# A change to a kernel

A Trainium2 kernel in raw Bass. Each change is traced through the code before it is run; then its result is given, and at the end why.

## The inputs

The reference program's inputs, by name, type and shape:

~~~text
x: float32 [4, 1024, 256]
ctx_1024: float32 [4, 77, 256]
L0_xattn_W: float32 [256, 256]
L0_xattn_b: float32 [256]
L0_ffn_w_router: float32 [256, 8]
L0_ffn_w1: float32 [8, 256, 1024]
L0_ffn_b1: float32 [8, 1024]
L0_ffn_w2: float32 [8, 1024, 256]
L0_ffn_b2: float32 [8, 256]
L1_xattn_Wk: float32 [256, 256]
L1_xattn_Wv: float32 [256, 256]
L1_xattn_bv: float32 [256]
L1_xattn_Wq: float32 [256, 256]
L1_xattn_bq: float32 [256]
L1_xattn_Wo: float32 [256, 256]
L1_xattn_bo: float32 [256]
L1_ffn_w_gate: float32 [1024, 256]
L1_ffn_w_up: float32 [1024, 256]
L1_ffn_w_down: float32 [256, 1024]
~~~

## The kernel

This version passes the check below. Parts that the changes do not touch are left out, as marked.

~~~python
from contextlib import ExitStack
import concourse.bass as bass
from concourse import mybir
ALU = mybir.AluOpType
ACT = mybir.ActivationFunctionType
AX = mybir.AxisListType
F32 = mybir.dt.float32
F16 = mybir.dt.float16
BF16 = mybir.dt.bfloat16
I32 = mybir.dt.int32
U32 = mybir.dt.uint32
P = 128
B, S, D = 4, 1024, 256
M = 77
E, TOP, H = 8, 2, 1024
KD, KH = D // P, H // P
# ... lines 17 to 23 stand in the diff
LN_EPS = 1e-5
Q_EPS = 1e-5
STAGES = 4
MAGIC = 1.5 * 2.0 ** 23
class Order:
    def __init__(self, eng, sem):
        self.eng, self.sem, self.n = eng, sem, 0
    def did(self, instruction):
        self.n += 1
        instruction.then_inc(self.sem, 1)
    def sync(self):
        if self.n:
            self.eng.wait_ge(self.sem, self.n)
    def clear(self):
        self.sync()
        self.eng.sem_clear(self.sem)
        self.n = 0
def build(nc, x, ctx_in, w0, b0, wr, w1, b1, w2, b2, wk, wv, bv, wq, bq, wo, bo, wg, wu, wd, out):
    x_rows = x.rearrange("b s d -> (b s) d")
    out_rows = out.rearrange("b s d -> (b s) d")
    x1_rows = nc.dram_tensor("x1_rows", (TOK, D), F32, kind="Internal").ap()
    sent = nc.dram_tensor("sent", (E * REGION, 2 * D), F16, kind="Internal").ap()
    made = nc.dram_tensor("made", (NBLK * BLK, D), F32, kind="Internal").ap()
    with ExitStack() as keep:
        def sb(name, shape, dt, stack=keep):
            return stack.enter_context(nc.sbuf_tensor(name, shape, dt))
        def sem(name):
            return keep.enter_context(nc.semaphore(name))
        def pair(name):
            return [sem(f"{name}{s}") for s in range(ST)]
        def pair_sb(name, shape, dt, stack):
            return [sb(f"{name}{s}", shape, dt, stack) for s in range(ST)]
        ps = keep.enter_context(nc.psum_tensor("ps", [P, 8, 512], F32))
        ident = sb("ident", [P, P], F32)
        ident16 = sb("ident16", [P, P], F16)
# ... lines 59 to 61 left out
        before = sb("before", [P, P], BF16)
# ... lines 63 to 65 left out
        ctx_sb = sb("ctx_sb", [M, B, D], F32)
        g0 = sb("g0", [P, KD, B * M], F32)
        c0 = sb("c0", [1, B * M], F32)
        g1 = sb("g1", [P, KD, B * M], F32)
        c1 = sb("c1", [1, B * M], F32)
        vo = sb("vo", [M, B, D], F32)
# ... lines 72 to 77 left out
        block_expert = sb("block_expert", [1, NBLK + 1], I32)
        block_row = sb("block_row", [1, NBLK + 1], I32)
        pad_row = sb("pad_row", [1, E], I32)
        bnum = sb("bnum", [1, NBLK + 1], F32)
# ... lines 82 to 86 left out
        w1h = sb("w1h", [P, E * KD, H], F16, s12)
        w1l = sb("w1l", [P, E * KD, H], F16, s12)
        w2h = sb("w2h", [P, E * KH, D], F16, s12)
        w2l = sb("w2l", [P, E * KH, D], F16, s12)
# ... lines 91 to 102 left out
        ctxT = sb("ctxT", [P, KD, B * M], F32, s0)
        eoT = sb("eoT", [P, KD, B * M], F32, s0)
        kpT = sb("kpT", [P, KD, B * M], F32, s0)
        vpT = sb("vpT", [P, KD, B * M], F32, s0)
        s0.close()
        s1 = ExitStack()
        xa = pair_sb("xa", [P, TJ, D], F32, s1)
        xn = pair_sb("xn", [P, TJ, D], F32, s1)
        xT = pair_sb("xT", [P, KD, TJ * P], F32, s1)
        pr = pair_sb("pr", [P, TJ, M], F32, s1)
        prT = pair_sb("prT", [M, TJ * P], F32, s1)
        rows = pair_sb("rows", [P, TJ, 2 * D], F16, s1)
        stage = [sb(f"stage{n}", [P, 1024], F32, s1) for n in range(STAGES)]
        stat = pair_sb("stat", [P, TJ, 6], F32, s1)
        mv = pair_sb("mv", [P, TJ, 2], F32, s1)
        nt = pair_sb("nt", [P, 5, TJ], F32, s1)
        nmax = pair_sb("nmax", [P, TJ], F32, s1)
        esum = pair_sb("esum", [P, TJ], F32, s1)
        rinv = pair_sb("rinv", [P, TJ], F32, s1)
        pe_ = pair_sb("pe_", [P, TJ, E], F32, s1)
        top = pair_sb("top", [P, TJ, E], F32, s1)
        topi = pair_sb("topi", [P, TJ, E], U32, s1)
        ex2 = pair_sb("ex2", [P, TJ * TOP], F32, s1)
        hot = pair_sb("hot", [P, TJ * TOP, E], F32, s1)
        picks = pair_sb("picks", [P, TJ, E], BF16, s1)
        pri = pair_sb("pri", [P, TJ, E], BF16, s1)
# ... lines 129 to 141 stand in the diff
        yhot = sb("yhot", [P, TILES * TOP, E], F32, st)
        ybase = sb("ybase", [P, TILES * TOP], F32, st)
        bcmp = sb("bcmp", [1, NBLK + 1, E], F32, st)
        bcnt = sb("bcnt", [1, NBLK + 1, E], F32, st)
        bexp = sb("bexp", [1, NBLK + 1], F32, st)
# ... lines 147 to 158 stand in the diff
        s3 = ExitStack()
        gy = sb("gy", [P, TJ * TOP, D], F32, s3)
        y_idx = sb("y_idx", [P, TJ * TOP], U32, s3)
        y_wt = sb("y_wt", [P, TJ * TOP], F32, s3)
        xe = pair_sb("xe", [P, TJ, D], F32, s3)
        wgT = sb("wgT", [P, KD, H], BF16, s3)
        wuT = sb("wuT", [P, KD, H], BF16, s3)
        wdT = sb("wdT", [P, KH, D], BF16, s3)
        xc = pair_sb("xc", [P, TJ, D], F32, s3)
        xn3 = pair_sb("xn3", [P, TJ, D], F32, s3)
        xT3 = pair_sb("xT3", [P, KD, TJ * P], F32, s3)
        pr3 = pair_sb("pr3", [P, TJ, M], F32, s3)
        prT3 = pair_sb("prT3", [M, TJ * P], F32, s3)
        stat3 = pair_sb("stat3", [P, TJ, 6], F32, s3)
        mv3 = pair_sb("mv3", [P, TJ, 2], F32, s3)
        nt3 = pair_sb("nt3", [P, 5, TJ], F32, s3)
        nmax3 = pair_sb("nmax3", [P, TJ], F32, s3)
        esum3 = pair_sb("esum3", [P, TJ], F32, s3)
        rinv3 = pair_sb("rinv3", [P, TJ], F32, s3)
# ... lines 178 to 182 left out
        relu = [sb(f"relu{n}", [P, H], F32, s3) for n in range(2)]
        hh = pair_sb("hh", [P, H], F32, s3)
        hr = pair_sb("hr", [P, H], F32, s3)
        hq = pair_sb("hq", [P, H], BF16, s3)
        hqT = pair_sb("hqT", [P, KH, P], BF16, s3)
# ... lines 188 to 205 left out
        bx_in, bxT_mm, bxT_made = sem("bx_in"), sem("bxT_mm"), sem("bxT_made")
        hid_mm, hid_made, hid_split = sem("hid_mm"), sem("hid_made"), sem("hid_split")
        b2_in, by_mm, by_made, by_out = sem("b2_in"), sem("by_mm"), sem("by_made"), sem("by_out")
# ... lines 209 to 212 left out
        y_in, pool_order3 = sem("y_in"), sem("pool_order3")
        x1_in, x2_made, ln3_guess, ln3_rstd, ln3, xT3_mm, xT3_made, score3_mm, score3_max, probs3 = (
            pair(n) for n in ("x1_in", "x2_made", "ln3_guess", "ln3_rstd", "ln3", "xT3_mm", "xT3_made",
                              "score3_mm", "score3_max", "probs3"))
        probsT3_mm, probsT3, attn3_mm, x3_made, ln4_guess, ln4_rstd, ln4, xq_made, xqT_mm, xqT_made = (
            pair(n) for n in ("probsT3_mm", "probsT3", "attn3_mm", "x3_made", "ln4_guess", "ln4_rstd", "ln4",
                              "xq_made", "xqT_mm", "xqT_made"))
        gate_mm, up_mm, relu_made, relu2_made, h_made, h_scale, h_round, hq_made, hqT_mm, hqT_made, down_mm = (
            sem(n) for n in ("gate_mm", "up_mm", "relu_made", "relu2_made", "h_made", "h_scale", "h_round", "hq_made",
                             "hqT_mm", "hqT_made", "down_mm"))
        xo_made, out_done = sem("xo_made"), pair("out_done")
        SMALL = 16 * 11
        SENT = 16 * TJ * TOP * B
        def bank_wide(s):
            return ps[:, 4 * s:4 * s + 2, :]
        def bank_c(s):
            return ps[:, 4 * s + 2, :]
        def bank_d(s):
# ... lines 231 to 236 stand in the diff
        down_ps = ps[:, 5, 0:D]
        attn_ps = ps[:, 6:8, :]
        def phase1(unit, loop, start=None):
            if start:
                start()
            with loop(0, B - 1) as b:
                unit((b, 0), (b, 1), (b + 1, 0))
                unit((b, 1), (b + 1, 0), (b + 1, 1))
            unit((B - 1, 0), (B - 1, 1), None)
            unit((B - 1, 1), None, None)
        def phase3(unit, loop, start=None):
            if start:
                start()
            def nth(u, b=0):
                return (b + u // ST, u % ST) if not isinstance(b, int) or 0 <= b * ST + u < B * ST else None
            def unit_at(u, b=0):
                unit(*nth(u, b), nth(u - 1, b), nth(u + 1, b), nth(u + 2, b), nth(u + 3, b))
            unit_at(0)
            with loop(0, B - 2) as b:
                unit_at(1, b)
                unit_at(2, b)
            for u in range(B * ST - 3, B * ST):
                unit_at(u)
        def tile_no(b, s, j):
            return b * (ST * TJ) + (s * TJ + j)
# ... lines 262 to 268 stand in the diff
            if which == 0:
                return bass.ds(e * KD + half, 1)
            return bass.ds(e * KH + half * (KH // 2), KH // 2)
        def staged(n, which):
            k = 1 if which == 0 else KH // 2
            return stage[n % STAGES][:].rearrange("p (k c) -> p k c", k=k)
        block = keep.enter_context(nc.Block())
        def pads(eng, experts):
            eng.wait_ge(zeros_made, 1)
            eng.wait_ge(pads_placed, 1)
            for e in experts:
                row = eng.value_load(pad_row[0:1, e:e + 1], min_val=0, max_val=E * REGION - BLK)
                eng.dma_start(block_rows(sent, row), zrow[:]).then_inc(pads_sent, 16)
        @block.sync
        def _(sp):
            for s in range(ST):
                sp.sem_inc(x1_out[s], 16)
            for n in range(STAGES):
                sp.sem_inc(low_done[n], 1)
            sp.dma_start(ctx_sb[:], ctx_in.rearrange("b m d -> m b d")).then_inc(ctx_in_sem, 16)
            for dst, src in ((w0_sb, w0), (wk_sb, wk), (wq_sb, wq), (wv_sb, wv), (wo_sb, wo), (wr_sb, wr)):
                sp.dma_start(dst[:], src.rearrange("(k p) d -> p k d", p=P)).then_inc(weights_in, 16)
# ... lines 291 to 300 left out
            def load_piece(b, n):
                e_off, which, half = stage_piece(n)
                sp.wait_ge(low_done[n % STAGES], b * (8 // STAGES) + n // STAGES + 1)
                if which == 0:
                    src = w1_p[bass.ds(b * 4 + e_off * 2 + half, 1)].rearrange("o p n -> p o n")
                else:
                    src = w2_p[bass.ds(b * 4 + e_off * 2 + half, 1)].rearrange("o p k n -> (o p) k n")
                sp.dma_start(staged(n, which), src).then_inc(stage_full[n % STAGES], 16)
            def sp_unit(routing, attention, first):
# ... lines 310 to 314 left out
                if first:
                    sp.wait_ge(ln2[s], b + 1)
                    load_x(*first)
                load_piece(b, 4 * s + 2)
                load_piece(b, 4 * s + 3)
            def sp_start():
                for s in range(ST):
                    load_x(0, s)
            phase1(sp_unit, sp.Fori, sp_start)
            for s in range(ST):
                sp.wait_ge(x1_out[s], 16 * B + 16)
                sp.wait_ge(picked[s], B)
            for n, w in enumerate((wg, wu, wd)):
                c = H // P if n < 2 else KD
                sp.dma_start(tern[n][:].rearrange("p (c n) -> p c n", c=c), w.rearrange("(c p) n -> p c n", p=P))\
                  .then_inc(tern_in[n], 16)
            pads(sp, range(0, E // 2))
            for s in range(ST):
                sp.wait_ge(rows_sent[s], SENT)
            for n in range(STAGES):
                sp.wait_ge(low_done[n], 8 // STAGES * B + 1)
            sp.wait_ge(pads_sent, 16 * E)
            sp.wait_ge(y_placed, 1)
            def load_block(n):
                row = sp.value_load(block_row[0:1, bass.ds(n, 1)], min_val=0, max_val=E * REGION - BLK)
                sp.dma_start(bx[:], block_rows(sent, row)).then_inc(bx_in, 16)
            load_block(0)
            sp.dma_start(b2_sb[:].rearrange("p e n -> p (e n)"),
                         b2.rearrange("(a e) n -> a (e n)", a=1).to_broadcast([P, E * D])).then_inc(b2_in, 16)
# ... lines 344 to 350 stand in the diff
                sp.dma_start(xe[s][:], token_rows(x1_rows, 0, s)).then_inc(x1_in[s], 16)
            def outputs(b, s):
                sp.wait_ge(xo_made, tile_no(b, s, TJ - 1) + 1)
                sp.dma_start(token_rows(out_rows, b, s), xo[s][:]).then_inc(out_done[s], 16)
            def x1_of(b, s):
                sp.dma_start(xe[s][:], token_rows(x1_rows, b, s)).then_inc(x1_in[s], 16)
            def sp_start():
                sp.wait_ge(x3_made[0], 1)
                x1_of(1, 0)
            def sp_unit(b, s, before_, second, first, prep):
                if prep:
                    sp.wait_ge(x3_made[prep[1]], prep[0])
                    x1_of(*prep)
                if before_:
                    outputs(*before_)
            phase3(sp_unit, sp.Fori, sp_start)
            outputs(B - 1, ST - 1)
            for s in range(ST):
                sp.wait_ge(out_done[s], 16 * B + 16)
        @block.gpsimd
        def _(pool):
# ... lines 372 to 386 left out
            g.tensor_copy(ident16[:], ident[:])
            g.tensor_copy(identb[:], ident[:]).then_inc(consts_made, 1)
            pool.wait_ge(setup_out, 13)
            g.memset(zrow[:], 0.0).then_inc(zeros_made, 1)
            g.iota(bnum[:], [[1, NBLK + 1]], base=0, channel_multiplier=0, allow_small_or_imprecise_dtypes=True)
            g.iota(prow[:], [[REGION, E]], base=0, channel_multiplier=0, allow_small_or_imprecise_dtypes=True)\
             .then_inc(consts_made, 1)
            turn = [pool.alloc_register(f"turn{s}") for s in range(ST)]
            for s in range(ST):
                pool.reg_mov(turn[s], 2)
            def low_half(b, n):
                e_off, which, half = stage_piece(n)
                at = weight_at(which, half, b * 2 + e_off)
                hi, lo = ((w1h, w1l), (w2h, w2l))[which]
                pool.wait_ge(high_done[n % STAGES], b * (8 // STAGES) + n // STAGES + 1)
                g.tensor_tensor(lo[:, at, :], staged(n, which), hi[:, at, :], ALU.subtract)\
                 .then_inc(low_done[n % STAGES], 1)
            def send(s, ns):
                for n in ns:
                    g.indirect_dma_start(sent, bass.IndirectOffsetOnAxis(x_slot[s][:, n:n + 1], 0),
                                         rows[s][:, n // TOP, :], None).then_inc(rows_sent[s], 16)
            def pool_unit1(routing, attention, first):
# ... lines 409 to 422 left out
            for n in range(3):
                w = tern[n][:]
                o.did(g.tensor_scalar(w, w, tscale[:, n:n + 1], MAGIC, ALU.mult, ALU.add))
# ... lines 426 to 431 left out
            pool.wait_ge(by_out, 16 * NBLK + 16)
# ... lines 433 to 436 left out
            for key, step in [("y_in", 16 * TJ * TOP), ("round", 1)] + \
                    [(f"{n}{s}", 16 if n == "x1" else 1) for n in ("x1", "g3", "g4") for s in range(ST)]:
# ... lines 439 to 443 left out
            def newton(b, s, guess, key, done):
                awaited(guess, 1, f"{key}{s}", b, b + 1)
                y, minus_half, t, off = (nt3[s][:, n, :] for n in (1, 2, 3, 4))
                for _ in range(3):
                    step(g.tensor_tensor(t, y, y, ALU.mult))
                    step(g.tensor_tensor(t, t, minus_half, ALU.mult))
                    step(g.tensor_scalar(t, t, 1.5, None, ALU.add))
# ... lines 451 to 453 left out
            def places(b, s):
                at = bass.ds(b * (ST * TJ * TOP) + s * TJ * TOP, TJ * TOP)
                g.tensor_copy(y_wt[:], weight[:, at])
                step(g.tensor_copy(y_idx[:], y_slot[:, at]))
            def gather(ns):
                for n in ns:
                    g.indirect_dma_start(gy[:, n, :], None, made,
                                         bass.IndirectOffsetOnAxis(y_idx[:, n:n + 1], 0)).then_inc(y_in, 16)
            def weighted(b, s):
                awaited(y_in, 16 * TJ * TOP, "y_in", b, b * ST + s + 1)
                weights = y_wt[:].rearrange("p (n o) -> p n o", o=1).broadcast_to([P, TJ * TOP, D])
                step(g.tensor_tensor(gy[:], gy[:], weights, ALU.mult))
            def summed(b, s):
                both = gy[:].rearrange("p (j k) n -> p j k n", k=TOP)
                step(g.tensor_tensor(both[:, :, 0, :], both[:, :, 0, :], both[:, :, 1, :], ALU.add))
                awaited(x1_in[s], 16, f"x1{s}", b, b + 1)
                g.tensor_tensor(xe[s][:], xe[s][:], both[:, :, 0, :], ALU.add).then_inc(x2_made[s], 1)
# ... lines 471 to 481 left out
            def pool_unit(b, s, before_, second, first, prep):
# ... lines 483 to 485 left out
                if first:
                    newton(*first, ln3_guess[s], "g3", ln3_rstd[s])
# ... lines 488 to 494 left out
                if first or second:
# ... lines 496 to 506 left out
        def _(act):
            a = nc.scalar
            BM = B * M
            def out_of(n, dst, src):
                act.wait_ge(setup_mm, n)
                a.activation(dst, src, ACT.Copy).then_inc(setup_out, 1)
            def two_pieces(bank):
                return ps[:, bank, :].rearrange("p (k n) -> p k n", k=KD)
            act.wait_ge(weights_in, SMALL)
            out_of(1, ctxT[:], ps[:, 0:2, 0:BM])
            out_of(2, bcols[:], ps[:, 6, 0:NROW])
# ... lines 518 to 521 left out
            out_of(7, kpT[:], ps[:, 0:2, 0:BM])
            act.wait_ge(setup_out, 2)
            act.wait_ge(setup_mm, 8)
            for k in range(KD):
                last = a.activation(eoT[:, k, :], ps[:, 2 + k, 0:BM], ACT.Identity, bias=bcols[:, k:k + 1])
            last.then_inc(setup_out, 1)
            act.wait_ge(setup_mm, 9)
            for k in range(KD):
                last = a.activation(vpT[:, k, :], ps[:, 4 + k, 0:BM], ACT.Identity, bias=bcols[:, 2 * KD + k:2 * KD + k + 1])
# ... lines 531 to 533 left out
            a.activation(g0[:], ps[:, 0:2, 0:BM], ACT.Copy)
            a.activation(c0[:], ps[0:1, 6, 0:BM], ACT.Copy).then_inc(setup_out, 1)
            act.wait_ge(setup_mm, 11)
            a.activation(g1[:], ps[:, 2:4, 0:BM], ACT.Copy, scale=scale)
            a.activation(c1[:], ps[0:1, 7, 0:BM], ACT.Copy, scale=scale).then_inc(setup_out, 1)
            for h in range(2):
                out_of(12 + h, vo[:, 2 * h:2 * h + 2, :], ps[0:M, 4 + h, :].rearrange("p (b n) -> p b n", b=2))
            def high_half(b, n):
# ... lines 542 to 544 left out
                a.activation((w1h, w2h)[which][:, at, :], staged(n, which), ACT.Copy).then_inc(high_done[n % STAGES], 1)
            def exponentials(probs_out, scores, neg_max, sums, done):
                for j in range(TJ):
                    last = a.activation(probs_out[:, j, :], scores[:, j, :], ACT.Exp,
                                        bias=neg_max[:, j:j + 1], accum_out=sums[:, j:j + 1])
                last.then_inc(done, 1)
            def scaled_rows(dst, src, numbers, j_done):
                for j in range(TJ):
                    last = a.activation(dst[:, j, :], src[:, j, :], ACT.Identity,
                                        bias=numbers[:, 4, j:j + 1], scale=numbers[:, 1, j:j + 1])
# ... lines 555 to 567 left out
            def exps1(b, s):
                act.wait_ge(score_max[s], b + 1)
                exponentials(pr[s], by_tile(bank_c(s), M), nmax[s], esum[s], probs[s])
            def probsT_out(b, s):
                act.wait_ge(probsT_mm[s], b + 1)
                a.activation(prT[s][:], bank_d(s)[0:M, :], ACT.Copy).then_inc(probsT[s], 1)
# ... lines 574 to 577 left out
            def act_unit1(routing, attention, first):
# ... lines 579 to 590 left out
                if first:
                    norm1(*first)
# ... lines 593 to 595 left out
                norm1(0, 0)
                xT1_out(0, 0)
                exps1(0, 0)
                probsT_out(0, 0)
                norm1(0, 1)
            phase1(act_unit1, act.Fori, act_start1)
            for n in range(3):
                act.wait_ge(tern_in[n], 16)
                if n:
                    act.wait_ge(tern_sum, n)
                a.activation(ternq[0], tern[n][:], ACT.Abs, accum_out=tsum[:, n:n + 1]).then_inc(tern_sum, 1)
            pads(act, range(E // 2, E))
            act.wait_ge(y_placed, 1)
            act.wait_ge(tables, 1)
            for s in range(ST):
                act.wait_ge(rows_sent[s], SENT)
            with act.Fori(0, NBLK) as n:
                e = act.value_load(block_expert[0:1, bass.ds(n, 1)], min_val=0, max_val=E - 1)
                for c in range(KH):
# ... lines 615 to 621 stand in the diff
                scaled_rows(xn3[s], (xe if rstd is ln3_rstd else xc)[s], nt3[s], done[s])
            def xT3_out(b, s):
                act.wait_ge(xT3_mm[s], b + 1)
                a.activation(xT3[s][:], attn_ps, ACT.Copy).then_inc(xT3_made[s], 1)
            def exps3(b, s):
                act.wait_ge(score3_max[s], b + 1)
                exponentials(pr3[s], by_tile(attn_ps[:, 0, :], M), nmax3[s], esum3[s], probs3[s])
            def probsT3_out(b, s):
                act.wait_ge(probsT3_mm[s], b + 1)
                a.activation(prT3[s][:], attn_ps[0:M, 1, :], ACT.Copy).then_inc(probsT3[s], 1)
            def xqT_out(b, s):
                act.wait_ge(xqT_mm[s], b + 1)
                a.activation(xqT[s][:], turned_ps.rearrange("p (k n) -> p k n", k=KD), ACT.Copy)\
                 .then_inc(xqT_made[s], 1)
            def hqT_out(t, j):
                act.wait_ge(hqT_mm, t + 1)
                a.activation(hqT[j % 2][:], turned_ps.rearrange("p (c n) -> p c n", c=KH), ACT.Copy)\
                 .then_inc(hqT_made, 1)
            def relu_squared(t, j):
# ... lines 641 to 644 left out
            def act_unit(b, s, before_, second, first, prep):
                for j in range(TJ):
# ... lines 647 to 659 left out
                    if j == 1 and first:
                        normalised(*first, ln3_rstd, ln3)
                    if j == 2:
                        if first:
                            xT3_out(*first)
                    if j == 3:
                        if second:
                            relu_squared(t + 1, 0)
                        if first:
                            exps3(*first)
                    act.wait_ge(h_scale, t + 1)
                    a.activation(hr[j % 2][:], hh[j % 2][:], ACT.Identity, bias=magic[:, 0:1],
# ... lines 672 to 684 left out
            hqT_out(tile_no(B - 1, ST - 1, TJ - 1), TJ - 1)
        @block.vector
        def _(dve):
            for s in range(ST):
# ... lines 689 to 693 left out
            def row_factors(src, stat_, mv_, nt_, done):
# ... lines 695 to 703 left out
                o.did(v.tensor_scalar(ve, mv_[:, :, 1], LN_EPS, None, ALU.add))
# ... lines 705 to 708 left out
                o.did(v.tensor_scalar(y.bitcast(I32), t.bitcast(I32), -1.0, float(0x5F3759DF), ALU.mult, ALU.add))
                for _ in range(3):
# ... lines 711 to 715 left out
                    o.did(v.scalar_tensor_tensor(y, t, 1.5, y, ALU.add, ALU.mult))
                o.sync()
                v.scalar_tensor_tensor(off, mv_[:, :, 0], -1.0, y, ALU.mult, ALU.mult).then_inc(done, 1)
            def neg_max(dst, src, done):
                v.tensor_reduce(dst[:], src, AX.X, ALU.max, negate=True).then_inc(done, 1)
# ... lines 721 to 725 left out
            def max1(b, s):
                dve.wait_ge(score_mm[s], b + 1)
                neg_max(nmax[s], by_tile(bank_c(s), M), score_max[s])
            def x1(b, s):
# ... lines 730 to 734 left out
                for j in range(TJ):
                    last = v.scalar_tensor_tensor(xa[s][:, j, :], out4[:, j, :], rinv[s][:, j:j + 1],
                                                  xa[s][:, j, :], ALU.mult, ALU.add)
# ... lines 738 to 750 left out
            def picked_experts(b, s):
# ... lines 752 to 765 left out
                at = bass.ds((b * ST + s) * TJ * TOP, TJ * TOP)
# ... lines 767 to 774 left out
                o.did(v.tensor_tensor(picks[s][:], pairs[:, :, 0, :], pairs[:, :, 1, :], ALU.add))
                for j in range(TJ):
                    o.sync()
                    o.did(v.tensor_tensor(prior[:, j + 1, :], prior[:, j, :], picks[s][:, j, :], ALU.add))
# ... lines 779 to 782 left out
            def places(b, s):
# ... lines 784 to 789 left out
                o.did(v.tensor_reduce(rk2[s][:], prod[s][:], AX.X, ALU.add))
                o.sync()
                at = bass.ds((b * ST + s) * TJ * TOP, TJ * TOP)
                o.did(v.tensor_copy(rank[:, at], rk2[s][:]))
                v.scalar_tensor_tensor(x_slot[s][:], ex2[s][:], float(REGION), rk2[s][:], ALU.mult, ALU.add)\
                 .then_inc(placed[s], 1)
            def dve_unit1(routing, attention, first):
# ... lines 797 to 800 left out
                if first:
                    first_norm(*first)
# ... lines 803 to 822 left out
            step(v.tensor_copy(cnt[:], ps[:, 0, 0:E]))
            v.tensor_tensor(pad_row[:], prow[:], cnt[0:1, :], ALU.add).then_inc(pads_placed, 1)
            step(v.tensor_scalar(nb[:], cnt[:], 1.0 / BLK, 0.5 - 0.5 / BLK, ALU.mult, ALU.add))
            step(v.tensor_scalar(nb[:], nb[:], MAGIC, None, ALU.add))
            step(v.tensor_scalar(nb[:], nb[:], MAGIC, None, ALU.subtract))
            step(v.memset(cum[:], 0.0))
            for e in range(E):
                step(v.tensor_tensor(cum[:, e + 1:e + 2], cum[:, e:e + 1], nb[:, e:e + 1], ALU.add))
            step(v.tensor_scalar(bexp[:, 0:1], cum[0:1, E:E + 1], 1.0, None, ALU.subtract))
            step(v.tensor_scalar(bnum[:], bnum[:], bexp[:, 0:1], None, ALU.min))
            NB1 = NBLK + 1
            step(v.tensor_tensor(bcmp[:], cum[0:1, 1:E + 1].unsqueeze(1).to_broadcast([1, NB1, E]),
                                 bnum[:].unsqueeze(2).to_broadcast([1, NB1, E]), ALU.is_le))
            v.tensor_reduce(bexp[:], bcmp[:], AX.X, ALU.add)
            step(v.tensor_tensor(bcnt[:], bcmp[:], nb[0:1, :].unsqueeze(1).to_broadcast([1, NB1, E]), ALU.mult))
            step(v.tensor_reduce(bcum[:], bcnt[:], AX.X, ALU.add))
            v.tensor_copy(block_expert[:], bexp[:])
            step(v.tensor_tensor(bnum[:], bnum[:], bcum[:], ALU.subtract))
            step(v.tensor_scalar(bnum[:], bnum[:], float(BLK), None, ALU.mult))
            v.scalar_tensor_tensor(block_row[:], bexp[:], float(REGION), bnum[:], ALU.mult, ALU.add)\
             .then_inc(tables, 1)
            NP_ = TILES * TOP
            step(v.tensor_tensor(yhot[:], iota8[:].unsqueeze(1).to_broadcast([P, NP_, E]),
                                 expert[:].unsqueeze(2).to_broadcast([P, NP_, E]), ALU.is_equal))
            step(v.tensor_tensor(yhot[:], yhot[:], cum[:, 0:E].unsqueeze(1).to_broadcast([P, NP_, E]), ALU.mult))
            step(v.tensor_reduce(ybase[:], yhot[:], AX.X, ALU.add))
            v.scalar_tensor_tensor(y_slot[:], ybase[:], float(BLK), rank[:], ALU.mult, ALU.add).then_inc(y_placed, 1)
            dve.wait_ge(y_placed, 1)
            dve.wait_ge(tern_total, 1)
            step(v.tensor_scalar(wmean[:], ps[:, 7, 0:3], 1.0 / (D * H), Q_EPS, ALU.mult, ALU.max))
# ... lines 853 to 860 stand in the diff
            with dve.Fori(0, NBLK) as n:
                e = dve.value_load(block_expert[0:1, bass.ds(n, 1)], min_val=0, max_val=E - 1)
                for c in range(0, KH, 2):
                    dve.wait_ge(hid_made, KH * n + c + 2)
                    o.did(v.tensor_copy(hidh[:, c:c + 2, :], hid[:, c:c + 2, :]))
                    o.sync()
                    v.tensor_tensor(hidl[:, c:c + 2, :], hid[:, c:c + 2, :], hidh[:, c:c + 2, :], ALU.subtract)\
# ... lines 868 to 878 stand in the diff
                for k in range(KD):
                    src = ps[:, 5 + k, :].bitcast(BF16)
                    if n < 2:
                        last = v.tensor_copy((wgT, wuT)[n][:, k, :], src)
                    else:
                        last = v.tensor_copy(wdT[:, :, k * P:(k + 1) * P], src.rearrange("p (c n) -> p c n", c=KH))
                last.then_inc(tern_out, 1)
            o.clear()
            def first_sum():
                dve.wait_ge(y_in, 16 * TJ * TOP)
                dve.wait_ge(x1_in[0], 16)
                for k in range(TOP):
                    for j in range(TJ):
                        n = j * TOP + k
                        last = v.scalar_tensor_tensor(xe[0][:, j, :], gy[:, n, :], y_wt[:, n:n + 1],
                                                      xe[0][:, j, :], ALU.mult, ALU.add)
                    if k < TOP - 1:
                        step(last)
                last.then_inc(x2_made[0], 1)
            def stats(src, s, done):
# ... lines 899 to 905 left out
                step(v.tensor_scalar(ve, mv3[s][:, :, 1], LN_EPS, None, ALU.add))
                v.tensor_scalar(minus_half, ve, -0.5, None, ALU.mult)
                step(v.tensor_scalar(t.bitcast(I32), ve.bitcast(I32), 1, None, ALU.logical_shift_right))
                v.tensor_scalar(y.bitcast(I32), t.bitcast(I32), -1.0, float(0x5F3759DF), ALU.mult, ALU.add)\
# ... lines 910 to 913 left out
            def max3(b, s):
                dve.wait_ge(score3_mm[s], b + 1)
                neg_max(nmax3[s], by_tile(attn_ps[:, 0, :], M), score3_max[s])
            def x3(b, s):
# ... lines 918 to 922 left out
                for j in range(TJ):
                    last = v.scalar_tensor_tensor(xc[s][:, j, :], out4[:, j, :], rinv3[s][:, j:j + 1],
                                                  xe[s][:, j, :], ALU.mult, ALU.add)
# ... lines 926 to 929 left out
            def row_scales(b, s):
# ... lines 931 to 935 left out
                for j in range(TJ):
                    last = v.tensor_scalar(xn3[s][:, j, :], xn3[s][:, j, :], xscale[s][:, j:j + 1], MAGIC,
                                           ALU.mult, ALU.add)
# ... lines 939 to 946 left out
            def x4(b, s, j):
                dve.wait_ge(down_mm, tile_no(b, s, j) + 1)
                v.scalar_tensor_tensor(xo[s][:, j, :], down_ps, hm[s][:, 4, j:j + 1], xc[s][:, j, :],
                                       ALU.mult, ALU.add).then_inc(xo_made, 1)
            def dve_unit(b, s, before_, second, first, prep):
                for j in range(TJ):
                    t = tile_no(b, s, j)
                    if j == 3 and first:
                        max3(*first)
# ... lines 956 to 973 left out
                    if j == 0 and first:
                        ln3_stats(*first)
# ... lines 976 to 1000 left out
            x4(B - 1, ST - 1, TJ - 1)
        @block.tensor
        def _(pe):
            BM = B * M
            for s in range(ST):
                pe.sem_inc(placed[s], 1)
            pe.sem_inc(by_made, 1)
            def mm(out_, lhsT, rhs, first, last):
                return nc.tensor.matmul(out_, lhsT, rhs, start=first, stop=last)
            def tr(out_, in_, identity):
                return nc.tensor.matmul(out_, in_, identity, start=True, stop=True, is_transpose=True)
            pe.wait_ge(consts_made, 1)
            pe.wait_ge(ctx_in_sem, 16)
            for k in range(KD):
                for b in range(B):
                    last = tr(ps[:, k, b * M:(b + 1) * M], ctx_sb[:, b, k * P:(k + 1) * P], ident[0:M, 0:M])
            last.then_inc(setup_mm, 1)
            pe.wait_ge(weights_in, SMALL)
            tr(ps[:, 6, 0:NROW], bcols_in[:], ident[0:NROW, 0:NROW]).then_inc(setup_mm, 1)
            for n, w in enumerate((w0_sb, wk_sb, wv_sb, wo_sb)):
                for k in range(KD):
                    for c in range(KD):
                        last = tr(ps[:, 2 + n, k * D + c * P:k * D + (c + 1) * P], w[:, c, k * P:(k + 1) * P], ident[:])
                last.then_inc(setup_mm, 1)
            def product(bank, w, rhs):
                for m in range(KD):
                    for k in range(KD):
                        last = mm(ps[:, bank + m, 0:BM], w[:, k, m * P:(m + 1) * P], rhs[:, k, :], k == 0, k == KD - 1)
# ... lines 1029 to 1034 left out
            for k in range(KD):
                mm(ps[0:1, 6, 0:BM], bcols[:, k:k + 1], eoT[:, k, :], k == 0, k == KD - 1)
            product(0, w0_sb, eoT).then_inc(setup_mm, 1)
            for k in range(KD):
                mm(ps[0:1, 7, 0:BM], bcols[:, KD + k:KD + k + 1], kpT[:, k, :], k == 0, k == KD - 1)
            product(2, wq_sb, kpT).then_inc(setup_mm, 1)
            pe.wait_ge(setup_out, 9)
            for b in range(B):
                dst = ps[0:M, 4 + b // 2, b % 2 * D:b % 2 * D + D]
                for k in range(KD):
                    mm(dst, vpT[:, k, b * M:(b + 1) * M], woT[:, k, :], k == 0, False)
                last = mm(dst, ones[0:1, 0:M], bo_row[:], False, True)
# ... lines 1047 to 1049 left out
            def transposed_tiles(s, src, identity, dst):
                for j in range(TJ):
                    for k in range(KD):
                        last = tr(dst[:, k, j * P:(j + 1) * P], src[:, j, k * P:(k + 1) * P], identity)
                return last
            def scores(bank, b, xT_, g_, c_):
                at = bass.ds(b * M, M)
                for j in range(TJ):
                    dst = bank[:, j * P:j * P + M]
                    for k in range(KD):
                        mm(dst, xT_[:, k, j * P:(j + 1) * P], g_[:, k, at], k == 0, False)
                    last = mm(dst, ones[0:1, :], c_[:, at], False, True)
                return last
            def transposed_probs(bank, pr_):
                for j in range(TJ):
                    last = tr(bank[0:M, j * P:(j + 1) * P], pr_[:, j, :], ident[:])
                return last
            def attend(banks, b, prT_, values):
                rhs = values[:, bass.ds(b, 1), :].rearrange("m o d -> m (o d)")
                for j in range(TJ):
                    last = mm(banks[:, j // 2, j % 2 * D:j % 2 * D + D], prT_[:, j * P:(j + 1) * P], rhs, True, True)
# ... lines 1071 to 1087 left out
            def logits(b, s):
                pe.wait_ge(xT2[s], b + 1)
                for j in range(TJ):
                    for k in range(KD):
                        last = mm(bank_c(s)[:, j * E:(j + 1) * E], xT[s][:, k, j * P:(j + 1) * P], wr_sb[:, k, :],
                                  k == 0, k == KD - 1)
                last.then_inc(logit_mm[s], 1)
            def ranks(b, s):
                pe.wait_ge(picked[s], b + 1)
                dst = bank_c(s)[:, 64:64 + TJ * E]
                mm(dst, before[:], picks[s][:].rearrange("p j e -> p (j e)"), True, False)
                mm(dst, onesb[:], pri[s][:].rearrange("p j e -> p (j e)"), False, True).then_inc(rank_mm[s], 1)
            def pe_unit1(routing, attention, first):
# ... lines 1101 to 1104 left out
                if attention:
                    turn_probs1(*attention)
                logits(*routing)
                if attention:
                    attend1(*attention)
                ranks(*routing)
            def pe_start1():
                turn1(0, 0)
                scores1(0, 0)
                turn_probs1(0, 0)
                attend1(0, 0)
            phase1(pe_unit1, pe.Fori, pe_start1)
            for s in range(ST):
                pe.wait_ge(placed[s], B + 1)
            mm(ps[:, 0, 0:E], onesb[:], prior[:, 0, :], True, True).then_inc(count_mm, 1)
            pe.wait_ge(tern_sum, 3)
            mm(ps[:, 7, 0:3], ones[:], tsum[:], True, True).then_inc(tern_total, 1)
            pe.wait_ge(tables, 1)
            for n in range(STAGES):
# ... lines 1124 to 1142 stand in the diff
                        lo = w1l[:, bass.ds(e * KD + k, 1), cols].rearrange("p a n -> p (a n)")
                        mm(dst, hi, bxT[:, k, :], k == 0, False)
                        mm(dst, hi, bxT[:, KD + k, :], False, False)
# ... lines 1146 to 1165 stand in the diff
                if n:
                    pe.wait_ge(tern_out, n)
                for k in range(KD):
                    for c in range(KH):
                        at = c * D + k * P if n < 2 else k * H + c * P
                        last = tr(ps[:, 5 + k, :].bitcast(BF16)[:, c * P:(c + 1) * P], ternq[n][:, at:at + P], identb[:])
                last.then_inc(tern_T, 1)
            pe.wait_ge(tern_out, 3)
            def turn3(b, s):
                pe.wait_ge(ln3[s], b + 1)
                transposed_tiles(s, xn3[s], ident[:], attn_ps).then_inc(xT3_mm[s], 1)
            def scores3(b, s):
                pe.wait_ge(xT3_made[s], b + 1)
                scores(attn_ps[:, 0, :], b, xT3[s], g1, c1).then_inc(score3_mm[s], 1)
            def turn_probs3(b, s):
                pe.wait_ge(probs3[s], b + 1)
                transposed_probs(attn_ps[:, 1, :], pr3[s]).then_inc(probsT3_mm[s], 1)
            def attend3(b, s):
# ... lines 1184 to 1189 left out
            def turn_hidden(t, j):
                pe.wait_ge(hq_made, t + 1)
                for c in range(KH):
                    last = tr(turned_ps[:, c * P:(c + 1) * P], hq[j % 2][:, c * P:(c + 1) * P], identb[:])
                last.then_inc(hqT_mm, 1)
            def down(t, j):
# ... lines 1196 to 1198 left out
                for c in range(KH):
                    last = mm(down_ps, hqT[j % 2][:, c, :], wdT[:, c, :], c == 0, c == KH - 1)
                last.then_inc(down_mm, 1)
            def widened(dst, w, s, j):
                for half in range(2):
                    n = slice(half * 512, half * 512 + 512)
                    for k in range(KD):
                        last = mm(dst[:, n], xqT[s][:, k, j * P:(j + 1) * P], w[:, k, n], k == 0, k == KD - 1)
# ... lines 1207 to 1215 left out
            def pe_unit(b, s, before_, second, first, prep):
                if not before_:
# ... lines 1218 to 1221 left out
                    scores3(*second)
                for j in range(TJ):
# ... lines 1224 to 1226 left out
                            pe.wait_ge(xqT_made[second[1]], second[0] + 1)
                        turn_hidden(t - 1, j - 1)
                    if j < TJ - 1:
                        up(s, t + 1, j + 1)
                    elif second:
                        gate(second[1], t + 1, 0)
                        up(second[1], t + 1, 0)
                    if j == 0 and second:
                        turn_probs3(*second)
                    if j or before_:
                        down(t - 1, j - 1)
                    if j < TJ - 2:
                        gate(s, t + 2, j + 2)
                    if j == 3 and second:
                        gate(second[1], t + 2, 1)
                    if j == 0 and second:
                        attend3(*second)
                    if j == 1 and first:
                        if second:
# ... lines 1246 to 1255 stand in the diff
                turn_probs3(0, 0)
                attend3(0, 0)
                pe.wait_ge(x3_made[0], 1)
                turn_integers(0, 0)
                turn3(0, 1)
            phase3(pe_unit, pe.Fori, pe_start)
            turn_hidden(tile_no(B - 1, ST - 1, TJ - 1), TJ - 1)
            down(tile_no(B - 1, ST - 1, TJ - 1), TJ - 1)
_INS = ['x', 'ctx_1024', 'L0_xattn_W', 'L0_xattn_b', 'L0_ffn_w_router', 'L0_ffn_w1', 'L0_ffn_b1', 'L0_ffn_w2',
        'L0_ffn_b2', 'L1_xattn_Wk', 'L1_xattn_Wv', 'L1_xattn_bv', 'L1_xattn_Wq', 'L1_xattn_bq', 'L1_xattn_Wo',
        'L1_xattn_bo', 'L1_ffn_w_gate', 'L1_ffn_w_up', 'L1_ffn_w_down']
def kernel(**inputs):
    import numpy as np
    import concourse.bacc as bacc
    from concourse.bass_utils import run_bass_kernel_spmd
    nc = bacc.Bacc("TRN2", target_bir_lowering=False, num_devices=1)
    arrays, args = {}, []
    for name in _INS:
# ... lines 1274 to 1279 left out
~~~

## The check

Each version is built for the chip and then run in the instruction-level simulator with its race detector on. The run must end, and the outputs must be finite and agree with the reference within bounds. A version can fail by a data race, a semaphore race, a deadlock, NaN or inf, wrong values, a read of memory that it has not written, or a refusal by the build. The simulator fills memory that was never written with NaN and refuses most reads of bytes that still belong to an earlier tile.

## Change 1, to the kernel above

~~~diff
--- before.py
+++ after.py
@@ -17,7 +17,7 @@
 TOK = B * S
 ST, TJ = 2, 4
 TILES = TOK // P
-BLK = 256
+BLK = P
 NBLK = TOK * TOP // BLK + E - 1
 REGION = TOK + BLK
 NROW = 3 * KD + E * KH
@@ -129,13 +129,14 @@
         prod = pair_sb("prod", [P, TJ * TOP, E], F32, s1)
         rk2 = pair_sb("rk2", [P, TJ * TOP], F32, s1)
         x_slot = pair_sb("x_slot", [P, TJ * TOP], U32, s1)
-        zrow = sb("zrow", [P, 2, 2 * D], F16, s1)
+        zrow = sb("zrow", [P, 2 * D], F16, s1)
         s1.close()
         tern = [sb(f"tern{n}", [P, H // P * D], F32, s12) for n in range(3)]
         ternq = [sb("ternq", [P, H // P * D], BF16, s12)[:]]
         ternq += [tern[0][:].bitcast(BF16)[:, n * H // P * D:(n + 1) * H // P * D] for n in range(2)]
         st = ExitStack()
-        sb("still_sent", [P, 12 * 1024], mybir.dt.uint8, st)
+        taken = ST * TJ * (4 * (M + 1) + 4 * P + 2 * 2 * D) - 2 * H // P * D
+        sb("still_sent", [P, taken], mybir.dt.uint8, st)
         cnt = sb("cnt", [P, E], F32, st)
         nb = sb("nb", [P, E], F32, st)
         cum = sb("cum", [P, E + 1], F32, st)
@@ -147,12 +148,12 @@
         bcum = sb("bcum", [1, NBLK + 1], F32, st)
         st.close()
         s2 = ExitStack()
-        bx = sb("bx", [P, 2, 2 * D], F16, s2)
+        bx = sb("bx", [P, 2 * D], F16, s2)
         bxT = sb("bxT", [P, 2 * KD, BLK], F16, s2)
         hid = sb("hid", [P, KH, BLK], F32, s2)
         hidh = sb("hidh", [P, KH, BLK], F16, s2)
         hidl = sb("hidl", [P, KH, BLK], F16, s2)
-        by = sb("by", [P, 2, D], F32, s2)
+        by = sb("by", [P, D], F32, s2)
         b2_sb = sb("b2_sb", [P, E, D], F32, s2)
         s2.close()
         s12.close()
@@ -231,6 +232,11 @@
             return ps[:, 4 * s + 3, :]
         def by_tile(ap, width):
             return ap.rearrange("p (j m) -> p j m", j=TJ)[:, :, 0:width]
+        HID_BANKS = (0, 1, 2, 3, 5, 7)
+        by_ps = ps[:, 4, 0:D]
+        bxT_ps = ps[:, 6, 0:KD * BLK].bitcast(F16).rearrange("p (c n) -> p c n", c=2 * KD)
+        def hid_ps(c):
+            return ps[:, HID_BANKS[c % len(HID_BANKS)], 0:BLK]
         gate_ps = ps[:, 0:2, :].rearrange("p a n -> p (a n)")
         up_ps = ps[:, 2:4, :].rearrange("p a n -> p (a n)")
         turned_ps = ps[:, 4, :].bitcast(BF16)
@@ -262,7 +268,7 @@
         def token_rows(rows_ap, b, s):
             return rows_ap[bass.ds(b * S + s * TJ * P, TJ * P), :].rearrange("(j p) d -> p j d", p=P)
         def block_rows(rows_ap, row):
-            return rows_ap[bass.ds(row, BLK), :].rearrange("(h p) c -> p h c", p=P)
+            return rows_ap[bass.ds(row, BLK), :]
         def stage_piece(n):
             return n // 4, n % 4 // 2, n % 2
         def weight_at(which, half, e):
@@ -344,7 +350,7 @@
             with sp.Fori(0, NBLK) as n:
                 sp.wait_ge(bxT_mm, n + 1)
                 load_block(n + 1)
-                sp.wait_ge(by_made, 2 * n + 3)
+                sp.wait_ge(by_made, n + 2)
                 sp.dma_start(block_rows(made, n * BLK), by[:]).then_inc(by_out, 16)
             sp.wait_ge(by_out, 16 * NBLK + 16)
             for s in range(ST):
@@ -615,7 +621,7 @@
                     act.wait_ge(hid_mm, KH * n + c + 1)
                     bias = bcols[:, bass.ds(e * KH + (3 * KD + c), 1)]
                     act.wait_ge(tables, 1)
-                    a.activation(hid[:, c, :], ps[:, c % 4, 0:BLK], ACT.Gelu_apprx_tanh, bias=bias)\
+                    a.activation(hid[:, c, :], hid_ps(c), ACT.Gelu_apprx_tanh, bias=bias)\
                      .then_inc(hid_made, 1)
             def normalised(b, s, rstd, done):
                 act.wait_ge(rstd[s], b + 1)
@@ -853,8 +859,7 @@
             v.reciprocal(tscale[:], wmean[:]).then_inc(tern_scaled, 1)
             def transposed_block(n):
                 dve.wait_ge(bxT_mm, n + 1)
-                v.tensor_copy(bxT[:], ps[:, 6, :].bitcast(F16).rearrange("p (c n) -> p c n", c=2 * KD))\
-                 .then_inc(bxT_made, 1)
+                v.tensor_copy(bxT[:], bxT_ps).then_inc(bxT_made, 1)
             transposed_block(0)
             dve.wait_ge(b2_in, 16)
             o.clear()
@@ -868,11 +873,9 @@
                      .then_inc(hid_split, 1)
                 transposed_block(n + 1)
                 dve.wait_ge(by_out, 16 * n + 16)
-                for h in range(2):
-                    dve.wait_ge(by_mm, 2 * n + h + 1)
-                    v.tensor_tensor(by[:, h, :], ps[:, 4 + h, 0:D],
-                                    b2_sb[:, bass.ds(e, 1), :].rearrange("p a n -> p (a n)"), ALU.add)\
-                     .then_inc(by_made, 1)
+                dve.wait_ge(by_mm, n + 1)
+                v.tensor_tensor(by[:], by_ps, b2_sb[:, bass.ds(e, 1), :].rearrange("p a n -> p (a n)"), ALU.add)\
+                 .then_inc(by_made, 1)
                 o.clear()
             for n in range(3):
                 dve.wait_ge(tern_T, n + 1)
@@ -1124,19 +1127,17 @@
                 pe.wait_ge(low_done[n], 8 // STAGES * B + 1)
             def transpose_block(n):
                 pe.wait_ge(bx_in, 16 * n + 16)
-                bank = ps[:, 6, :].bitcast(F16).rearrange("p (c n) -> p c n", c=2 * KD)
-                for h in range(2):
-                    for c in range(2 * KD):
-                        last = tr(bank[:, c, h * P:(h + 1) * P], bx[:, h, c * P:(c + 1) * P], ident16[:])
+                for c in range(2 * KD):
+                    last = tr(bxT_ps[:, c, :], bx[:, c * P:(c + 1) * P], ident16[:])
                 last.then_inc(bxT_mm, 1)
             transpose_block(0)
             with pe.Fori(0, NBLK) as n:
                 e = pe.value_load(block_expert[0:1, bass.ds(n, 1)], min_val=0, max_val=E - 1)
                 pe.wait_ge(bxT_made, n + 1)
                 for c in range(KH):
-                    if c >= 4:
-                        pe.wait_ge(hid_made, KH * n + c - 3)
-                    dst = ps[:, c % 4, 0:BLK]
+                    if c >= len(HID_BANKS):
+                        pe.wait_ge(hid_made, KH * n + c - len(HID_BANKS) + 1)
+                    dst = hid_ps(c)
                     cols = slice(c * P, (c + 1) * P)
                     for k in range(KD):
                         hi = w1h[:, bass.ds(e * KD + k, 1), cols].rearrange("p a n -> p (a n)")
@@ -1146,20 +1147,17 @@
                         last = mm(dst, lo, bxT[:, k, :], False, k == KD - 1)
                     last.then_inc(hid_mm, 1)
                 transpose_block(n + 1)
-                pe.wait_ge(by_made, 2 * n + 1)
-                for h in range(2):
-                    dst = ps[:, 4 + h, 0:D]
-                    rows_ = slice(h * P, (h + 1) * P)
-                    for c in range(KH):
-                        if h == 0 and c % 2 == 0:
-                            pe.wait_ge(hid_split, KH // 2 * n + c // 2 + 1)
-                        hi = w2h[:, bass.ds(e * KH + c, 1), :].rearrange("p a n -> p (a n)")
-                        lo = w2l[:, bass.ds(e * KH + c, 1), :].rearrange("p a n -> p (a n)")
-                        mm(dst, hidh[:, c, rows_], hi, c == 0, False)
-                        mm(dst, hidh[:, c, rows_], lo, False, False)
-                        last = mm(dst, hidl[:, c, rows_], hi, False, c == KH - 1)
-                    last.then_inc(by_mm, 1)
-            pe.wait_ge(by_made, 2 * NBLK + 1)
+                pe.wait_ge(by_made, n + 1)
+                for c in range(KH):
+                    if c % 2 == 0:
+                        pe.wait_ge(hid_split, KH // 2 * n + c // 2 + 1)
+                    hi = w2h[:, bass.ds(e * KH + c, 1), :].rearrange("p a n -> p (a n)")
+                    lo = w2l[:, bass.ds(e * KH + c, 1), :].rearrange("p a n -> p (a n)")
+                    mm(by_ps, hidh[:, c, :], hi, c == 0, False)
+                    mm(by_ps, hidh[:, c, :], lo, False, False)
+                    last = mm(by_ps, hidl[:, c, :], hi, False, c == KH - 1)
+                last.then_inc(by_mm, 1)
+            pe.wait_ge(by_made, NBLK + 1)
             pe.wait_ge(bxT_made, NBLK + 1)
             for n in range(3):
                 pe.wait_ge(tern_quant, n + 1)
@@ -1246,10 +1244,10 @@
                             pe.wait_ge(x3_made[second[1]], second[0] + 1)
                         turn3(*first)
                     if j == 2:
+                        if first:
+                            scores3(*first)
                         if second:
                             turn_integers(*second)
-                        if first:
-                            scores3(*first)
             def pe_start():
                 turn3(0, 0)
                 scores3(0, 0)
~~~

### Trace

1. The diff in order:
 - BLK goes 256 to 128, so NBLK = 8192/128 + 7 = 71 (was 39) and REGION = 4224.
 - zrow becomes [P, 512].
 - still_sent is sized by `taken`.
 - bx and by lose their half axis.
 - HID_BANKS, by_ps (bank 4), bxT_ps (bank 6) and hid_ps are new.
 - block_rows becomes 2-D.
 - SP's by_made target becomes n + 2.
 - The Gelu read and the bxT copy use the new views.
 - DVE makes one `by` per block.
 - PE transposes 4 pieces, uses six hidden banks and one by group.
 - PE's final by_made wait becomes NBLK + 1.
 - scores3 moves ahead of turn_integers at j == 2.

2. Shapes. bx is [128, 512] F16 and `block_rows(sent, row)` is [128, 512]. by is [128, 256] F32 and the `made` rows are [128, 256]. zrow matches a 128-row slice of sent. bxT_ps takes 256 fp32 words, hence 512 F16, viewed as [128, 4, 128], equal to bxT. Each transpose fills 128 two-byte slots from a 4-byte boundary, an even length, which the Trainium skill's PSUM page says puts each element at its own address. These transposes accumulate nothing, so clearing each other's bits in bank 6 is harmless.

3. Block count. nb is cnt/128 + 0.5 - 0.00390625, rounded by MAGIC. cnt = 0 gives 0.496 and 0; cnt = 1 gives 0.504 and 1; 128 gives 1.496 and 1; 129 gives 1.504 and 2. That is the ceiling. The ceilings sum to at most 64 + 7 = 71 = NBLK. The tables hold 72 entries, and `load_block(n + 1)` at n = 70 reads entry 71, clamped by the min with cum[E] - 1.

4. Does any block read rows of sent that nobody wrote? An expert with cnt = 4096 has 32 blocks ending at 4096; one with 129 reads up to 256, and the pads cover 129 to 256. The largest pad_row is 7·4224 + 4096 = 33664, exactly the value_load maximum E*REGION - BLK. SP waits on rows_sent and on pads_sent 16·E before loading. y_slot stays below 71·128 = 9088 rows of `made`, all written after 71 trips. Closed.

5. The overlay, in bytes from the start of s1. xa, xn and xT take 8192 each, to 24576. pr is 1232 each, or 1248 if padded to 32, reaching 27072. prT adds 4096 (31168), rows 8192 (39360). tern takes 24576 and ternq 4096, ending at 28672. taken = 8·(312 + 512 + 1024) - 4096 = 10688, so the still tensors start at 39360, precisely the padded end of rows. Unpadded, rows would end at 39328, also covered. In-flight sends therefore keep their source.

6. Are the stages safe under the still tensors? cnt, nb and cum take 128, yhot 2048, ybase 256, bcmp and bcnt 2304 each, bexp and bcum 288 each: 7616, ending at 46976. Stage 0 is 39360 to 43456 and stage 1 ends at 47552. The old start 40960 and the older 5.3 KiB also lay in stages 0 and 1: the same two buffers must be finished. The DVE waits before `step(v.tensor_copy(cnt[:]...` are left out, but the need they serve is unchanged in kind, since every load and subtraction spans whole stage buffers.

7. s2 moves more. From 28672: bx to 29696, bxT to 30720, hid to 34816, hidh to 36864, hidl to 38912, by to 39936, b2_sb to 48128. Now a DMA (b2_sb) lands on cnt, yhot, bcmp, bexp and part of the stages, where formerly hidh and hidl lay. Can it overtake DVE? SP passes `sp.wait_ge(y_placed, 1)` first, and y_placed is on the final y_slot op, the last printed reader of these tensors. The earlier bexp readers stand before it on the strict FIFO DVE queue, with `step` calls between. SP has also waited on low_done for all stages and on rows_sent. zrow lies past 55744, beyond b2_sb now, and pads_sent is awaited anyway. by overlaps cnt from 39360 and is written by DVE later. Closed by SP's y_placed wait.

8. Hidden banks: c = 0..7 use 0, 1, 2, 3, 5, 7, 0, 1. At n = 0, c = 6 waits hid_made 1 and c = 7 waits 2, the Gelu of the previous holder. In the middle, n = 35, c = 6 waits 281, i.e. the first Gelu of that trip. For c < 6 of trip n + 1 there is no direct wait: PE already waited for hid_split 4n + 4, whose last value needs hid_made 8n + 8. So banks 5 and 7 are drained too.

9. First use of bank 7: DVE reads `ps[:, 7, 0:3]` for wmean. Could PE's c = 5 overwrite it? That read is a `step`, then the reciprocal, then transposed_block(0) increments bxT_made; PE waits bxT_made 1 before any hidden matmul. Bank 0 (cnt) is covered by the tables wait, and the phase 1 banks by placed. Bank 5 at the end: tern transposes write banks 5 and 6 after the last by group required all hid_split, and after bxT_made 72. No bank conflict arises.

10. by_made starts at 1. PE trip 0 waits 1, trip 35 waits 36 (35 DVE additions), trip 70 waits 71. DVE adds once after by_mm n + 1; SP waits n + 2, i.e. that trip's addition; the final PE wait is 72 = 71 + 1. by_out 16n + 16 guards by. Its base increment is not printed, but SP's unchanged total `16 * NBLK + 16` needs it. No count is off.

11. Other reuse in the loop. bx is reloaded after bxT_mm n + 1; bxT is overwritten only after bxT_mm n + 2, issued behind the hidden matmuls. DVE rewrites hidh after by_mm of the trip before. ACT rewrites hid only after hid_mm, for which PE passed the previous hid_split. bxT_made for n + 1 precedes the by addition, and PE issues transpose_block(n + 1) before the by group, so no cycle forms.

12. The swap. scores3(first) waits xT3_made, which ACT gives at its j == 2 from xT3_mm; PE did turn3(first) at j == 1. Could ACT be stuck in xqT_out(second) beforehand? The printed PE wait on xqT_made precedes a turn_hidden after turn_integers, fitting an ACT call at j == 3; the exact ACT line is left out. Banks: scores3 writes bank 6, already read by xT3_out; xqT_out reads bank 4. DVE's max3(first) at j == 3 merely gets its input sooner. The printed lines give no cycle.

13. Space shrinks in s2 and zrow, and the tables grow by 128 bytes each. Everything traced closes. The riskiest new access is b2_sb's DMA over the still tensors, closed by `sp.wait_ge(y_placed, 1)`; the next is the swapped scores3, whose ACT counterpart is partly unseen. The expectation is a pass.

Verdict before the run: it passes the check (chance of passing: 86 in 100).

### Result

The version passed the check.

## Why change 1 passed

A near version read memory that it had not written, or went out of bounds:

~~~text
RuntimeError: Attempt to read data for sbuf tensor rows1 (id: 65) accessed memory that's potentially conflicting with
  - cnt (line 49, 
~~~

From that version to this one:

~~~diff
--- before.py
+++ after.py
@@ -136,5 +136,5 @@
         ternq += [tern[0][:].bitcast(BF16)[:, n * H // P * D:(n + 1) * H // P * D] for n in range(2)]
         st = ExitStack()
-        taken = ST * TJ * (4 * M + 4 * P + 2 * 2 * D) - 2 * H // P * D
+        taken = ST * TJ * (4 * (M + 1) + 4 * P + 2 * 2 * D) - 2 * H // P * D
         sb("still_sent", [P, taken], mybir.dt.uint8, st)
         cnt = sb("cnt", [P, E], F32, st)
~~~

The easiest place to break was the overlay. The change replaces a 12288-byte `still_sent` with a computed one that leaves no slack.

`rows` begins after xa, xn and xT (24576 bytes), `pr` and `prT`. One `pr` holds 4·77·4 = 1232 bytes. The near version counts `4 * M`, so taken = 10656 and `cnt` starts at 28672 + 10656 = 39328. This version counts `4 * (M + 1)`, giving 10688 and 39360.

If each `pr` occupies 1248 bytes, `rows1` spans 35264 to 39360. `cnt`, 32 bytes per partition, would then lie exactly on its tail in the near version and just past it here. The message fits: a read of `rows1` met memory now belonging to `cnt`. The message does not name the reader; it is likely the `indirect_dma_start` in `send`, reading its source after the DVE has written `cnt`. The `placed` chain before the counts says slots are computed, not that rows have been sent.

So `taken` with `M + 1` keeps `cnt` clear. The old 12288 bytes, starting `cnt` at 40960, protected the earlier kernel. The message shows that bytes of `rows1` had passed to `cnt` before a read of them; that this read is a send is inferred. The 32-byte rounding is inferred from code and message together.

On a chip. No chip run of this version is shown, and a pass in the simulator leaves that open.

The trace in hindsight. The forecast was right. Step 5 decided it: it placed the end of `rows` at 39360 and met it with taken = 10688. It held padded and unpadded ends both open, and the near run settles that the padded one applies.

Step 7 is false in "lands on cnt": `b2_sb` starts at 39936, while `cnt` occupies 39360 to 39392, under `by`, as the same step says later. `yhot` and what follows are what `b2_sb` reaches. The closing wait on `y_placed` still holds for those.

Step 6 has a small slip in "5.3 KiB": the old tensors after `still_sent` sum to 5312 bytes, about 5.2 KiB, which still ends inside stage 1. Step 6 rested on left-out DVE waits, step 10 on an unprinted `by_out` base increment, and step 12 guessed the ACT order at j == 3. The pass shows no fault from these in the simulator, but it does not confirm the guessed lines. Step 13 ranked the `b2_sb` DMA riskiest, although the near fault lay in step 5's margin.

To carry over. When a spacer that protects in-flight DMA sources is resized to an exact sum, add up each tensor at its allocated size, rounding included, and compare the end of the last live source with the first new tensor.
